# A change to a kernel

A Trainium2 kernel in raw Bass for eight cores. Each change is traced through the code before it is run; then its result is given, and at the end why.

## The inputs

From the reference program:

~~~python
kernel_name = 'mk_seq_postln_d1_jaxref_r8_698a29'
_drawn_inputs = setup_inputs
def setup_inputs(seed: int=0):
    np.random.seed(seed)
    _w = jnp.asarray
    def _L0_attn_setup():
        import jax, jax.numpy as jnp
        import numpy as np
        B, L = (4, 256)
        D_MODEL, D_INNER, D_STATE, DT_RANK, D_CONV = (128, 256, 16, 64, 4)
        key = jax.random.key(seed)
        ks = jax.random.split(key, 10)
        s = lambda k, shape, sc: jax.random.normal(k, shape, dtype=jnp.float32) * sc
        return {'x': s(ks[0], (B, L, D_MODEL), 1.0), 'W_in': s(ks[1], (2 * D_INNER, D_MODEL), D_MODEL ** (-0.5)), 'conv_w': s(ks[2], (D_INNER, D_CONV), D_CONV ** (-0.5)), 'conv_b': s(ks[3], (D_INNER,), 0.02), 'A_log': jnp.log(jnp.arange(1, D_STATE + 1, dtype=jnp.float32)), 'D': jnp.ones((D_INNER,), dtype=jnp.float32), 'W_x': s(ks[4], (DT_RANK + 2 * D_STATE, D_INNER), D_INNER ** (-0.5)), 'W_dt': s(ks[5], (D_INNER, DT_RANK), DT_RANK ** (-0.5)), 'b_dt': s(ks[6], (D_INNER,), 0.02) - 4.0, 'W_out': s(ks[7], (D_MODEL, D_INNER), D_INNER ** (-0.5))}
    _L0_attn_in = _L0_attn_setup()
    def _L0_ffn_setup():
        import jax, jax.numpy as jnp
        import numpy as np
        E = 8
        K = 2
        D = 128
        P = 512
        key = jax.random.key(seed)
        ks = jax.random.split(key, 8)
        s = lambda fan_in: 1.0 / np.sqrt(fan_in)
        x = jax.random.normal(ks[0], (2, 256, D), dtype=jnp.float32)
        W1 = jax.random.normal(ks[1], (E, D, P), dtype=jnp.float32) * s(D)
        b1 = jax.random.normal(ks[2], (E, P), dtype=jnp.float32) * 0.01
        W2 = jax.random.normal(ks[3], (E, P, D), dtype=jnp.float32) * s(P)
        b2 = jax.random.normal(ks[4], (E, D), dtype=jnp.float32) * 0.01
        Wr = jax.random.normal(ks[5], (D, E), dtype=jnp.float32) * s(D)
        br = jax.random.normal(ks[6], (E,), dtype=jnp.float32) * 0.01
        return {'x': x, 'W1': W1, 'b1': b1, 'W2': W2, 'b2': b2, 'Wr': Wr, 'br': br}
    _L0_ffn_in = _L0_ffn_setup()
    _d = {'L0_attn_x': _L0_attn_in['x'], 'L0_attn_W_in': _L0_attn_in['W_in'], 'L0_attn_conv_w': _L0_attn_in['conv_w'], 'L0_attn_conv_b': _L0_attn_in['conv_b'], 'L0_attn_A_log': _L0_attn_in['A_log'], 'L0_attn_D': _L0_attn_in['D'], 'L0_attn_W_x': _L0_attn_in['W_x'], 'L0_attn_W_dt': _L0_attn_in['W_dt'], 'L0_attn_b_dt': _L0_attn_in['b_dt'], 'L0_attn_W_out': _L0_attn_in['W_out'], 'L0_ffn_W1': _L0_ffn_in['W1'], 'L0_ffn_b1': _L0_ffn_in['b1'], 'L0_ffn_W2': _L0_ffn_in['W2'], 'L0_ffn_b2': _L0_ffn_in['b2'], 'L0_ffn_Wr': _L0_ffn_in['Wr'], 'L0_ffn_br': _L0_ffn_in['br']}
    _x0 = _d['L0_attn_x']
    _d['L0_attn_x'] = jax.random.normal(jax.random.fold_in(jax.random.key(seed), 1), (4, 1024, 128), dtype=_x0.dtype)
    del _x0
    return _d
def setup_inputs(seed=0):
    import zlib
    import numpy as np
    out = dict(_drawn_inputs(seed))
    spreads = {'L0_attn_D': (1.0, 0.2)}
    factors = {'L0_attn_b_dt': 64.0,
     'L0_ffn_b1': 8.0,
     'L0_ffn_b2': 8.0,
     'L0_attn_W_x': 8.0,
     'L0_attn_W_dt': 8.0,
     'L0_attn_A_log': 8.0}
    for name, (base, spread) in spreads.items():
        noise = np.random.default_rng([zlib.crc32(name.encode()), seed]).standard_normal(out[name].shape)
        drawn = base * np.exp(spread * noise) if base else spread * noise
        out[name] = jnp.asarray(drawn.astype(out[name].dtype))
    for name, factor in factors.items():
        out[name] = (out[name] * factor).astype(out[name].dtype)
    return out
~~~

## The kernel

This version passes the check below. Parts that the changes do not touch are left out, as marked.

~~~python
from contextlib import ExitStack
import numpy as np
import concourse.bass as bass
# ... lines 4 to 19 stand in the diff
    DI = wdt_in.shape[1]
    DH = DI // P
    RK = wdt_in.shape[0] - 1
    NS = (P - RK) // 4
    NE, PF = 2 * w1_in.shape[0], w1_in.shape[3]
    NC = PF // P
    TILES = HALF // P
    CHUNKS = 2
    TC = HALF // CHUNKS
    NT = TC // P
    TAPS = 4
# ... lines 31 to 38 left out
    NP = NS // 2
    PAIRS = CHUNKS * NP
    EF_RING, ABAR_RING, RING = 5, 6, 2
    Q = P // 2
    DG = DI // Q
    PAIR = DG * TC
    EXPERTS_HELD = 4
    HIDDEN = EXPERTS_HELD * NC
# ... lines 47 to 51 left out
    def sb(name, shape, dt=F32, scope=ctx):
        return scope.enter_context(nc.sbuf_tensor(name, shape, dt))
    def ps(name, shape):
        return ctx.enter_context(nc.psum_tensor(name, shape, F32))
    def sem(name):
        return ctx.enter_context(nc.semaphore(name))
    with ctx:
        mats = sb("mats", [P, 2 * DH + 2, P])
        wx, wout, ident, later_t = mats[:, 0:DH], mats[:, DH:2 * DH], mats[:, 2 * DH], mats[:, 2 * DH + 1]
        ones = sb("ones", [P, P])
        select = sb("select", [P, 2 * NS, Q], F32R)
        fold, turn_pick, d_diag = sb("fold", [P, Q]), sb("turn_pick", [P, 2]), sb("d_diag", [P, DH, P])
        w_in = sb("w_in", [P, 2 * DI])
        wdt = sb("wdt", [RK + 1, DI])
        vec = sb("vec", [P, NV])
        conv_w = vec[:, at["conv_w"]].rearrange("p (h k) -> p h k", h=DH)
        conv_b, d_skip, b1, b2, wr, br, alog, flag = (
            vec[:, at[n]] for n in ("conv_b", "d", "b1", "b2", "wr", "br", "alog", "flag"))
        a_exp, a_neg = sb("a_exp", [P, NS + NP]), sb("a_neg", [P, NS + NP])
        wr_hi, wr_lo = sb("wr_hi", [P, NE], F32R), sb("wr_lo", [P, NE], F32R)
# ... lines 72 to 75 left out
        x_sb = sb("x_sb", [P, TOKENS])
        xs_m = sb("xs_m", [P, DH, HALF])
        gate = sb("gate", [P, DH, HALF])
        bc_parts = sb("bc_parts", [P, HALF], F32R)
        b_warm = sb("b_warm", [P, TILES, NS, 2])
        u_w = sb("u_w", [P, TILES, DI])
        dt_both, u_both = sb("dt_both", [P, DG, HALF]), sb("u_both", [P, DG, HALF])
        h = [sb(f"h{i}", [P, DG, TC]) for i in range(RING)]
        hc = [sb(f"hc{i}", [P, DG, TC]) for i in range(RING)]
# ... lines 85 to 101 left out
        w2 = sb("w2", [P, NE, NC, DM], scope=before_ctx)
        hidden = sb("hidden", [P, HIDDEN, TC], scope=before_ctx)
        ef_room = [sb(f"ef{i}", [P, PAIR], scope=before_ctx) for i in range(EF_RING)]
        abar = sb("abar", [P, ABAR_RING, PAIR], scope=before_ctx)
        before_ctx.close()
        w2_lo = sb("w2_lo", [P, NE, NC, DM], F32R)
        hidden_lo_ring = sb("hidden_lo", [P, HIDDEN, TC], F32R)
        w2_hi_room = [sb(f"w2_hi{i}", [P, PAIR], F32R) for i in range(EF_RING)]
# ... lines 110 to 127 stand in the diff
        dt_late = h[0][:].rearrange("p g t -> p (g t)")[:, 0:DI]
        warmup = ef_room[0][:]
        w2_hi = [w[:, 0:2 * PF].rearrange("p (e c d) -> p e c d", e=2, c=NC) for w in w2_hi_room[0:NE // 2]]
        hidden_hi = hidden_hi_room[:, 0:EXPERTS_HELD, 0:NC * TC].rearrange("p e (c t) -> p e c t", c=NC)
        hidden_of, hidden_lo = (ring[:].rearrange("p (e c) t -> p e c t", c=NC) for ring in (hidden, hidden_lo_ring))
# ... lines 133 to 142 stand in the diff
        ysum_bank = banks[6]
        wide = banks[4:6]
        y_of = [(banks[7], banks[1])[e % 2] for e in range(NE)] + [(banks[7], banks[1], banks[2], banks[3])[e % 4] for e in range(NE)]
        attn_bank = [(banks[7], banks[0])[c][:, 0:TC] for c in range(CHUNKS)]
        x1t_bank = [(banks[1], banks[2])[c][:, 0:TC] for c in range(CHUNKS)]
        score_bank = [(banks[7], banks[3])[c][:, 0:NT * NE] for c in range(CHUNKS)]
        route_bank = [(banks[1], banks[3])[c][0:NE, 0:TC] for c in range(CHUNKS)]
        sum_bank = [(banks[6], banks[0])[c][:, 0:TC] for c in range(CHUNKS)]
        route_dram = nc.dram_tensor("route_scratch", (CHUNKS, NE, TC), F32, kind="Internal").ap()
        w_xr_loaded, w_z_loaded = sem("w_xr_loaded"), sem("w_z_loaded")
# ... lines 153 to 160 stand in the diff
        xr_ready, conv_begun, conv_step, tail_step = sem("xr_ready"), sem("conv_begun"), sem("conv_step"), sem("tail_step")
        xs_ready, z_ready, gate_ready = sem("xs_ready"), sem("z_ready"), sem("gate_ready")
# ... lines 163 to 174 stand in the diff
        h0_copied, b_warm_cleared = sem("h0_copied"), sem("b_warm_cleared")
        ef_read = sem("ef_read")
        gated, attn_ready = sem("gated"), sem("attn_ready")
        ln1_step, ln1_pow, ln1_done = sem("ln1_step"), sem("ln1_pow"), sem("ln1_done")
        ln2_step, ln2_pow, ln2_done = sem("ln2_step"), sem("ln2_pow"), sem("ln2_done")
        x1t_ready, x1t_hi_done, x1t_lo_done = sem("x1t_ready"), sem("x1t_hi_done"), sem("x1t_lo_done")
        score_ready, router_step, router_exp, route_turned, route_copied = (
            sem("score_ready"), sem("router_step"), sem("router_exp"), sem("route_turned"), sem("route_copied"))
        route_stored = sem("route_stored")
        weight_loaded = [sem(f"weight_loaded{i}") for i in range(4)]
# ... lines 185 to 198 left out
        def hidden_room_free(engine, e, j):
            if e >= EXPERTS_HELD:
                engine.wait_ge(y_ready, NE + e - EXPERTS_HELD + 1)
            elif (e, j) == (0, 0):
# ... lines 203 to 207 left out
                engine.wait_ge(hidden_hi_dve, HI_ON_DVE.index((e, j)) + 1)
        def tokens(c):
# ... lines 210 to 217 stand in the diff
        @block.sync
        def _(sp):
            sp.dma_start(w_in[:, 0:DI], w_in_in[0]).then_inc(w_xr_loaded, 16)
            sp.dma_start(x_sb[:, 0:HALF], xt[0]).then_inc(xw_loaded, 16)
            sp.dma_start(x_sb[:, HALF:TOKENS], xt[1]).then_inc(xm_loaded, 16)
            sp.dma_start(mats[:], mats_in).then_inc(mats_loaded, 16)
            sp.dma_start(w_in[:, DI:2 * DI], w_in_in[1]).then_inc(w_z_loaded, 16)
# ... lines 225 to 254 stand in the diff
                sp.dma_start(route_dram[c], route_rows[:]).then_inc(route_stored, 16)
                sp.wait_ge(route_stored, 16 * (c + 1))
                for k in range(4):
                    if c > 0:
                        sp.wait_ge(y_taken, NE * (c - 1) + 2 * k + 2)
                    sp.dma_start(weight[:, 2 * k:2 * k + 2, :],
                                 route_dram[c, 2 * k:2 * k + 2].partition_broadcast(P)).then_inc(weight_loaded[k], 16)
                if c > 0:
                    sp.wait_ge(ln2_done, c)
# ... lines 264 to 270 left out
        def _(pool):
# ... lines 272 to 276 left out
            pool.memset(b_warm[:], 0.0).then_inc(b_warm_cleared, 1)
            def over_partitions(rows):
                return rows.unsqueeze(2).to_broadcast([P, 2 * NS, Q])
            pool.wait_ge(mats_loaded, 16)
            pool.tensor_tensor(select[:], over_partitions(ident[:, RK:RK + 2 * NS]), over_partitions(ident[:, RK + 2 * NS:P]),
                               ALU.add).then_inc(select_set, 1)
            def rest_of_w1(k):
                two = slice(2 * k, 2 * k + 2)
# ... lines 285 to 307 stand in the diff
                pool.tensor_tensor(r[:], v[:], minus_half[:], ALU.pow).then_inc(done, 1)
            def route_exp(c):
                pool.wait_ge(router_step, ROUTER_STEPS * c + 3)
                pool.tensor_tensor(e_below[:], euler[:], below[:], ALU.pow).then_inc(router_exp, 1)
            def add_expert(c, e):
# ... lines 313 to 315 left out
                pool.tensor_tensor(total[c % 2][:], total[c % 2][:], weighted[e % 2][:], ALU.add).then_inc(ffn_added, 1)
# ... lines 317 to 351 left out
        def _(act):
            act.dma_start(vec[:], vec_in).then_inc(vec_loaded, 16)
            act.preload_act_table(ACT.Silu)
            def conv_begin(k):
# ... lines 356 to 358 left out
                act.activation(dst[:, i, :], xr_bank[k], ACT.Identity, bias=conv_b[:, i:i + 1],
                               scale=conv_w[:, i, TAPS - 1:TAPS]).then_inc(conv_begun, 1)
            def silu_x(k):
                dst = xs_w if k < DH else xs_m[:]
                act.wait_ge(conv_step, (TAPS - 1) * (k + 1))
                act.activation(dst[:, k % DH, :], dst[:, k % DH, :], ACT.Silu).then_inc(xs_ready, 1)
            def round_w1(k):
                act.wait_ge(w1_loaded[k], 16)
                act.copy(w1_hi[:, 2 * k:2 * k + 2], w1_raw[:, 2 * k:2 * k + 2]).then_inc(w1_hi_done, 1)
# ... lines 368 to 433 stand in the diff
                elif n >= ABAR_RING:
                    act.wait_ge(scan_done, n - ABAR_RING + 1)
                act.activation(abar_of[n], dt_both[:, :, tokens(c)], ACT.Exp,
                               scale=a_neg[:, NS + k:NS + k + 1]).then_inc(abar_ready, 1)
            def copy_h0_rows(k):
                act.wait_ge(ef_read, 2 * k + 2)
                if k > 1:
                    act.wait_ge(h0_turned, k - 1)
                act.copy(h0_rows[k % 2][:], h0_rows_bank[k % 2]).then_inc(h0_copied, 1)
            def carry_out(k):
                act.wait_ge(scan_done, k + 1)
                act.copy(carry[1][:, k, :], h[k % RING][:, :, TC - 1]).then_inc(carried, 1)
            def carry_in(k):
# ... lines 447 to 475 stand in the diff
                    round_w1({4: 1, 6: 2, 7: 3}[k])
            for n in range(NP + 1, PAIRS - 2):
                decay(n)
                if n == NP + 1:
                    carry_out(NP - 1)
            decay(PAIRS - 2)
            decay(PAIRS - 1)
# ... lines 483 to 497 left out
            def gelus(c):
                for pair in range(NE * NC // 2):
# ... lines 500 to 503 left out
                    G, E = NE * NC // 2 * c + pair, NE * c + 2 * pair // NC
# ... lines 505 to 524 left out
        def _(dve):
# ... lines 526 to 537 left out
            def conv_taps(k):
                dst = xs_w if k < DH else xs_m[:]
                i = k % DH
                done = (TAPS - 1) * k
                dve.wait_ge(conv_begun, k + 1)
                if k >= DH:
                    dve.wait_ge(tail_step, (TAPS - 1) * DH)
                for back in range(1, TAPS):
                    tap = conv_w[:, i, TAPS - 1 - back:TAPS - back]
                    if back > 1:
                        dve.wait_ge(conv_step, done)
                    ins = dve.scalar_tensor_tensor(out=dst[:, i, back:HALF], in0=xr_bank[k][:, 0:HALF - back], scalar=tap,
# ... lines 550 to 628 stand in the diff
                    dve.wait_ge(carried, min(n - RING + 1, NP))
                for g in range(DG):
                    ins = dve.tensor_tensor_scan(h[n % RING][:, g], abar_of[n][:, g], drive[:, g],
                                                 carry[c][:, k, g:g + 1], ALU.mult, ALU.add)
                ins.then_inc(scan_done, 1)
# ... lines 634 to 710 left out
            def weigh(c, e):
                E = NE * c + e
# ... lines 713 to 738 left out
                statistics(c, attn_bank[c], stats, meanvar, vareps, ln1_step)
            def norm1_end(c):
# ... lines 741 to 746 stand in the diff
            gate_y(0)
            scan(8)
# ... lines 749 to 800 left out
        def _(pe):
# ... lines 802 to 806 left out
            for k in range(2 * DH):
                i, side = k % DH, k // DH
# ... lines 809 to 812 left out
            def gate_in(i):
                pe.matmul(z_bank[i], w_in[:, DI + i * P:DI + (i + 1) * P], x_sb[:, HALF:TOKENS], start=True,
                          stop=True).then_inc(z_ready, 1)
            def project_warm(i):
                pe.wait_ge(xs_ready, i + 1)
                return pe.matmul(xdbl_bank[0:RK, :], wx[:, i, 0:RK], xs_w[:, i, :], start=(i == 0), stop=(i == DH - 1))
# ... lines 819 to 836 stand in the diff
            for t in reversed(range(TILES)):
                ins = pe.matmul(vw_bank[:, t, :], dt_rank_w[:, t * P:(t + 1) * P], wdt[:], start=True, stop=True)
# ... lines 839 to 869 stand in the diff
                for i in range(DH):
                    pe.matmul(ysum_bank[:, i * TC:(i + 1) * TC], d_diag[:, i, :], xs_m[:, i, tokens(c)], start=(i == 0),
                              stop=False)
            def sum_pair(n):
                pe.wait_ge(hc_done, n + 1)
                for g in range(DG):
                    i, q = divmod(g, 2)
                    ins = pe.matmul(ysum_bank[q * Q:(q + 1) * Q, i * TC:(i + 1) * TC], fold[:], hc[n % RING][:, g, :],
                                    start=False, stop=(n % NP == NP - 1 and i == DH - 1))
                ins.then_inc(hc_summed, 1)
            def spread(bank, row, n, ready):
                c = n // NP
                pe.matmul(bank, select[RK:P, row:row + 2].rearrange("p r q -> p (r q)"),
# ... lines 883 to 891 stand in the diff
            def rows_of_c(n):
                pe.wait_ge(drive_done, n + 1)
                if n > 0:
                    pe.wait_ge(hc_done, n)
                spread(c_rows, NS + 2 * (n % NP), n, c_ready)
# ... lines 897 to 900 left out
            def start_state(s):
# ... lines 902 to 904 left out
                if s == 0:
                    pe.wait_ge(warm_copied, 2)
# ... lines 907 to 913 stand in the diff
            def turn_states(k):
                if k == 0:
                    pe.wait_ge(picks_set, 2)
                pe.wait_ge(h0_copied, k + 1)
                for g in range(DG):
                    for j in range(2):
                        ins = pe.matmul(h0_turn_bank[k % 2][j * Q:(j + 1) * Q, g:g + 1], h0_rows[k % 2][:, g * Q:(g + 1) * Q],
                                        turn_pick[:, j:j + 1], start=True, stop=True)
                ins.then_inc(h0_turned, 1)
# ... lines 923 to 930 left out
            def out_projection(c):
                pe.wait_ge(gated, c + 1)
                for t in range(NT):
                    for i in range(DH):
                        ins = pe.matmul(attn_bank[c][:, t * P:(t + 1) * P], gated_y[:, i, t * P:(t + 1) * P], wout[:, i, :],
                                        start=False, stop=(t == NT - 1 and i == DH - 1))
                ins.then_inc(attn_ready, 1)
            def x1_turn(c):
                pe.wait_ge(ln1_done, c + 1)
                for t in range(NT):
                    ins = pe.transpose(x1t_bank[c][:, t * P:(t + 1) * P], x1[:, c * NT + t, :], ident)
# ... lines 942 to 948 left out
            def scores(c):
# ... lines 950 to 952 left out
                for t in range(NT):
                    w = slice(t * P, (t + 1) * P)
                    ins = split_product(score_bank[c][:, t * NE:(t + 1) * NE], x1t_hi[:, w], x1t_lo[:, w], wr_hi[:], wr_lo[:])
                ins.then_inc(score_ready, 1)
            def first_layer(c, e):
                for k in range(0, NC, 2):
                    G = (NE * NC * c + NC * e + k) // 2
                    if c == 0 and e % 2 == 0 and k == 0:
                        pe.wait_ge(w1_split, e // 2 + 1)
# ... lines 962 to 968 stand in the diff
                        w = slice((k + j) * P, (k + j + 1) * P)
                        ins = split_product(wide[G % 2][:, j * TC:(j + 1) * TC], w1_hi[:, e, w], w1_lo[:, e, w], x1t_hi[:],
                                            x1t_lo[:], rhs_lo_ready=(x1t_lo_done, c + 1) if e + k + j == 0 else None)
                    ins.then_inc(w1_ready, 1)
            def second_layer(c, e):
                E = NE * c + e
# ... lines 975 to 986 left out
                if c > 0:
                    pe.wait_ge(w2_split, e // 2 + 1)
                    for k in range(NC):
                        if k % 2 == 0:
                            half = e, k // 2
# ... lines 992 to 995 left out
                        i, hi, lo = e % (EXPERTS_HELD), w2_hi[e // 2][:, e % 2, k, :], w2_lo[:, e, k, :]
                        ins = split_product(y_of[E][:, 0:TC], hi, lo, hidden_hi[:, i, k], hidden_lo[:, i, k], k == 0, k == NC - 1)
# ... lines 998 to 1102 left out
    half = length // 2
# ... lines 1104 to 1120 left out
        np.eye(P, dtype=np.float32)[:, None], np.tri(P, k=-1, dtype=np.float32)[:, None]], axis=1)
    in_parts = lambda w, n: w.reshape(w.shape[0], n, -1).transpose(1, 0, 2)
    w1 = np.asarray(inputs["L0_ffn_W1"])
    w2 = np.asarray(inputs["L0_ffn_W2"])
# ... lines 1125 to 1133 left out
    for core in range(CORES):
# ... lines 1135 to 1151 left out
~~~

## The check

Each version is built for the chip and then run in the instruction-level simulator with its race detector on. The run must end, and the outputs must be finite and agree with the reference within bounds. A version can fail by a data race, a semaphore race, a deadlock, NaN or inf, wrong values, a read of memory that it has not written, or a refusal by the build. The simulator fills memory that was never written with NaN and refuses most reads of bytes that still belong to an earlier tile.

## Change 1, to the kernel above

~~~diff
--- before.py
+++ after.py
@@ -4,16 +4,12 @@
 from concourse import mybir
 F32 = mybir.dt.float32
 F32R = mybir.dt.float32r
-U8 = mybir.dt.uint8
 ALU = mybir.AluOpType
 ACT = mybir.ActivationFunctionType
 AX_X = mybir.AxisListType.X
 CORES = 8
 P = 128
 EPS = 1e-5
-LOG1P_SMALL = 2.0 ** -8
-EXP_CAP = 40.0
-EXP_LN = "natural_log_exp_and_others"
 def mamba_moe_half(nc, xt, w_in_in, mats_in, wdt_in, vec_in, w1_in, w2_in, out):
     DM, HALF = xt.shape[1:]
     TOKENS = 2 * HALF
@@ -110,18 +106,13 @@
         hidden_hi_room = sb("hidden_hi", [P, ABAR_RING, PAIR], F32R)
         ef = [e[:].rearrange("p (c d) -> p c d", c=TILES) for e in ef_room]
         w1_raw = hidden[:].rearrange("p a b -> p (a b)").rearrange("p (e f) -> p e f", e=NE)
-        w2_flat = w2[:].rearrange("p e c d -> p (e c d)")
         weight_flat = weight[:].rearrange("p e t -> p (e t)")
         WIDE = DH * HALF
         xs_w = weight_flat[:, 0:WIDE].rearrange("p (h t) -> p h t", h=DH)
         dt_w = weight_flat[:, WIDE:2 * WIDE].rearrange("p (c d) -> p c d", c=TILES)
-        dt_m, u_m = (w2_flat[:, i * WIDE:(i + 1) * WIDE].rearrange("p (h t) -> p h t", h=DH) for i in range(2))
-        abar_flat = abar[:].rearrange("p n r -> p (n r)")
-        e_w, l_w, p_w, e_m, l_m, p_m = (abar_flat[:, i * WIDE:(i + 1) * WIDE] for i in range(6))
         h_flat, hc_flat = (ring[1][:].rearrange("p g t -> p (g t)") for ring in (h, hc))
-        small_w, small_m = (h_flat[:, i * WIDE // 4:(i + 1) * WIDE // 4].bitcast(U8) for i in range(2))
+        dt_m = h_flat.rearrange("p (i t) -> p i t", i=DH)
         dt_rank_w, dt_rank_m = (hc_flat[0:RK + 1, i * HALF:(i + 1) * HALF] for i in range(2))
-        bc_low = hc[0][RK + 2 * NS:P].rearrange("p g t -> p (g t)")[:, 0:HALF]
         def by_group(flat):
             return flat.rearrange("p (g t) -> p g t", g=DG)
         abar_of = [by_group(abar[:, n % ABAR_RING]) for n in range(PAIRS - 1)] + [by_group(ef_room[-1][:])]
@@ -133,10 +124,10 @@
         A, B, C = ps("A", [P, 1024]), ps("B", [P, 1024]), ps("C", [P, 1024])
         bank6, bank7 = ps("bank6", [P, 512]), ps("bank7", [P, 512])
         banks = [A[:, 0:512], A[:, 512:1024], B[:, 0:512], B[:, 512:1024], C[:, 0:512], C[:, 512:1024], bank6[:], bank7[:]]
-        xr_bank, z_bank, xdbl_bank = banks[0:4], (banks[7], banks[4]), banks[6]
+        xr_bank, z_bank, xdbl_bank = banks[0:4], (banks[5], banks[4]), banks[6]
         bw_bank = banks[7][:, 0:TILES * NS].rearrange("p (c s) -> p c s", c=TILES)
-        vw_bank, vm_bank = A[:].rearrange("p (c d) -> p c d", c=TILES), banks[2:4]
-        xst_bank = later_bank = C[:].rearrange("p (c d) -> p c d", c=TILES)
+        xst_bank, vm_bank = A[:].rearrange("p (c d) -> p c d", c=TILES), [b.rearrange("p (i t) -> p i t", i=DH) for b in banks[2:4]]
+        vw_bank = later_bank = C[:].rearrange("p (c d) -> p c d", c=TILES)
         b_rows, c_rows, drive = banks[0][:, 0:TC], banks[0][:, TC:2 * TC], by_group(B[:])
         h0_turn_bank = [banks[i][:, DI:DI + DG] for i in (7, 1)]
         h0_rows_bank = [banks[i][:, 0:DI] for i in (7, 1)]
@@ -153,8 +144,8 @@
         xw_loaded, xm_loaded, vec_loaded = sem("xw_loaded"), sem("xm_loaded"), sem("vec_loaded")
         mats_loaded, wdt_loaded, w1_loaded = sem("mats_loaded"), sem("wdt_loaded"), [sem(f"w1_loaded{i}") for i in range(4)]
         w2_loaded = sem("w2_loaded")
-        dt_crossed, u_crossed, dt_own, u_own = sem("dt_crossed"), [sem(f"u_crossed{c}") for c in range(CHUNKS)], sem("dt_own"), sem("u_own")
-        dt_own_moved, u_own_moved = sem("dt_own_moved"), sem("u_own_moved")
+        dt_crossed, u_crossed = ([sem(f"{n}_crossed{c}") for c in range(CHUNKS)] for n in ("dt", "u"))
+        dt_own, u_own, dt_own_moved = sem("dt_own"), [sem(f"u_own{c}") for c in range(CHUNKS)], sem("dt_own_moved")
         warmup_set, dve_set, pool_set, wr_split, select_set, picks_set, d_diag_ready, h0_cleared = (
             sem("warmup_set"), sem("dve_set"), sem("pool_set"), sem("wr_split"), sem("select_set"), sem("picks_set"),
             sem("d_diag_ready"), sem("h0_cleared"))
@@ -163,12 +154,10 @@
         xdbl_w_ready, b_warm_ready, warm_copied = sem("xdbl_w_ready"), sem("b_warm_ready"), sem("warm_copied")
         xdbl_m_ready, main_copied, bc_ready = sem("xdbl_m_ready"), sem("main_copied"), sem("bc_ready")
         v_w_ready, v_m_ready, xst_ready = sem("v_w_ready"), sem("v_m_ready"), sem("xst_ready")
-        abs_done, exp_done, ln_done, soft_step = (
-            [sem(f"{n}_{side}") for side in ("w", "m")] for n in ("abs_done", "exp_done", "ln_done", "soft_step"))
-        xst_copied, late_summed = sem("xst_copied"), sem("late_summed")
-        dt_w_ready, dt_m_ready, u_w_ready, u_m_ready = sem("dt_w_ready"), sem("dt_m_ready"), sem("u_w_ready"), sem("u_m_ready")
+        late_summed, bc_rounded = sem("late_summed"), sem("bc_rounded")
+        dt_w_ready, dt_m_ready, u_w_ready = sem("dt_w_ready"), sem("dt_m_ready"), sem("u_w_ready")
         a_exp_ready, a_ready, later_ready = sem("a_exp_ready"), sem("a_ready"), sem("later_ready")
-        e_ready, f_pool, h0_turned = sem("e_ready"), sem("f_pool"), sem("h0_turned")
+        e_ready, f_dve, f_pool, h0_turned = sem("e_ready"), sem("f_dve"), sem("f_pool"), sem("h0_turned")
         carry_ready, carried = sem("carry_ready"), sem("carried")
         abar_ready, b_ready, c_ready = sem("abar_ready"), sem("b_ready"), sem("c_ready")
         drive_done, scan_done, hc_done, hc_summed = sem("drive_done"), sem("scan_done"), sem("hc_done"), sem("hc_summed")
@@ -210,8 +199,10 @@
             return slice(c * TC, (c + 1) * TC)
         def tiles(c):
             return slice(c * NT, (c + 1) * NT)
-        def columns(i):
-            return slice(i * WIDE // 2, (i + 1) * WIDE // 2)
+        LATE, EARLY = slice(TILES // 2, TILES), slice(0, TILES // 2)
+        BY_DVE = 2
+        def half_of_channels(j):
+            return slice(j * Q, (j + 1) * Q)
         def over_groups(rows):
             return rows.unsqueeze(1).to_broadcast([P, DG, TC])
         block = ctx.enter_context(nc.Block())
@@ -225,30 +216,23 @@
             sp.dma_start(wdt[:], wdt_in).then_inc(wdt_loaded, 16)
             for k in range(4):
                 sp.dma_start(w1_raw[:, 2 * k:2 * k + 2], w1_in[k]).then_inc(w1_loaded[k], 16)
-            def half_of_channels(j):
-                return slice(j * Q, (j + 1) * Q)
-            for k in range(DH):
-                i = DH - 1 - k
-                sp.wait_ge(dt_m_ready, k + 1)
+            def cross_dt(c):
+                sp.wait_ge(dt_m_ready, c + 1)
                 for j in range(2):
-                    sp.dma_start(dt_both[half_of_channels(j), 2 * i + 1 - j, :], dt_m[half_of_channels(1 - j), i, :]).then_inc(dt_crossed, 16)
-            for c in range(CHUNKS):
-                sp.wait_ge(u_m_ready, c + 1)
+                    sp.dma_start(dt_both[half_of_channels(1 - j), j::2, tokens(c)],
+                                 dt_m[half_of_channels(j), :, tokens(c)]).then_inc(dt_crossed[c], 16)
+            def cross_u(c):
                 for j in range(2):
-                    sp.dma_start(u_both[half_of_channels(j), 1 - j::2, tokens(c)],
-                                 u_m[half_of_channels(1 - j), :, tokens(c)]).then_inc(u_crossed[c], 16)
+                    sp.wait_ge(u_own[c], j + 1)
+                    sp.dma_start(u_both[half_of_channels(1 - j), j::2, tokens(c)],
+                                 u_both[half_of_channels(j), j::2, tokens(c)]).then_inc(u_crossed[c], 16)
+            cross_dt(0)
+            cross_u(0)
+            cross_dt(1)
             for j in range(2):
                 sp.dma_start(dt_both[half_of_channels(j), j::2, tokens(1)],
                              dt_m[half_of_channels(j), :, tokens(1)]).then_inc(dt_own_moved, 16)
-                sp.dma_start(u_both[half_of_channels(j), j::2, tokens(1)],
-                             u_m[half_of_channels(j), :, tokens(1)]).then_inc(u_own_moved, 16)
-            sp.wait_ge(dt_crossed, 16 * 2 * DH)
-            sp.wait_ge(dt_own, 2)
-            sp.wait_ge(u_own, 2)
-            for c in range(CHUNKS):
-                sp.wait_ge(u_crossed[c], 16 * 2)
-            sp.wait_ge(dt_own_moved, 16 * 2)
-            sp.wait_ge(u_own_moved, 16 * 2)
+            cross_u(1)
             sp.dma_start(w2[:], w2_in).then_inc(w2_loaded, 16)
             for c in range(CHUNKS):
                 sp.wait_ge(route_copied, c + 1)
@@ -285,23 +269,9 @@
                 pool.wait_ge(w1_hi_done, k + 1)
                 pool.tensor_tensor(w1_lo[:, two], w1_raw[:, two], w1_hi[:, two].bitcast(F32), ALU.subtract).then_inc(w1_split, 1)
             rest_of_w1(0)
-            pool.wait_ge(dt_w_ready, 1)
-            pool.tensor_tensor(dt_late, dt_w[:, TILES - 2], dt_w[:, TILES - 1], ALU.add).then_inc(late_summed, 1)
-            late, early = slice(TILES // 2, TILES), slice(0, TILES // 2)
-            for k, half in enumerate((late, early)):
-                pool.wait_ge(xst_copied, 1)
-                pool.wait_ge(dt_w_ready, k + 1)
-                pool.tensor_tensor(u_w[:, half], dt_w[:, half], u_w[:, half], ALU.mult).then_inc(u_w_ready, 1)
-            lo = bc_parts[RK + 2 * NS:P, :]
-            pool.wait_ge(main_copied, 3)
             pool.wait_ge(u_w_ready, 2)
-            pool.tensor_tensor(lo, bc_low, lo.bitcast(F32), ALU.subtract).then_inc(bc_ready, 1)
-            pool.wait_ge(bc_ready, 1)
-            for k, half in enumerate((late, early)):
-                pool.wait_ge(e_ready, k + 1)
-                pool.tensor_tensor(ef[0][:, half], ef[0][:, half], u_w[:, half], ALU.mult).then_inc(f_pool, 1)
-            for s in range(1, NS):
-                pool.wait_ge(e_ready, s + 2)
+            for s in range(BY_DVE, NS):
+                pool.wait_ge(e_ready, s + BY_DVE + 1)
                 pool.tensor_tensor(ef[s % EF_RING][:], ef[s % EF_RING][:], u_w[:], ALU.mult).then_inc(f_pool, 1)
             def power(step, value, done, v, r):
                 pool.wait_ge(step, value)
@@ -368,66 +338,46 @@
             def gate_z(i):
                 act.wait_ge(z_ready, i + 1)
                 act.activation(gate[:, i, :], z_bank[i], ACT.Silu).then_inc(gate_ready, 1)
-            def soft_exp_w(k):
-                w = columns(1 - k)
-                act.wait_ge(abs_done[0], k + 1)
-                act.activation(e_w[:, w], e_w[:, w], ACT.Softplus).then_inc(exp_done[0], 1)
-            def soft_ln_w(k):
-                w = columns(1 - k)
-                act.wait_ge(exp_done[0], k + 1)
-                act.activation(l_w[:, w], e_w[:, w], ACT.Ln, bias=1.0).then_inc(ln_done[0], 1)
+            def d_row(i):
+                act.wait_ge(mats_loaded, 16)
+                act.activation(d_diag[:, i, :], ident, ACT.Copy, scale=d_skip[:, i:i + 1]).then_inc(d_diag_ready, 1)
             act.wait_ge(vec_loaded, 16)
+            act.copy(wr_hi[:], wr).then_inc(wr_split, 1)
             conv_begin(0)
             conv_begin(1)
             conv_begin(2)
+            d_row(0)
             silu_x(0)
             conv_begin(3)
             gate_z(0)
+            d_row(1)
             silu_x(1)
             gate_z(1)
             act.wait_ge(xdbl_w_ready, 1)
             act.copy(dt_rank_w[0:RK, :], xdbl_bank[0:RK, :]).then_inc(warm_copied, 1)
             round_w1(0)
-            act.wait_ge(xst_ready, 1)
-            act.copy(u_w[:], xst_bank).then_inc(xst_copied, 1)
             silu_x(2)
-            act.copy(wr_hi[:], wr).then_inc(wr_split, 1)
             silu_x(3)
             act.preload_act_table(ACT.Softplus)
-            soft_exp_w(0)
-            soft_exp_w(1)
             act.wait_ge(xdbl_m_ready, 1)
             act.copy(dt_rank_m[0:RK, :], xdbl_bank[0:RK, :]).then_inc(main_copied, 1)
-            soft_ln_w(0)
-            soft_ln_w(1)
+            for k, half in enumerate((LATE, EARLY)):
+                act.wait_ge(v_w_ready, k + 1)
+                act.activation(dt_w[:, half], vw_bank[:, half], ACT.Softplus).then_inc(dt_w_ready, 1)
+            for c in range(CHUNKS):
+                act.wait_ge(v_m_ready, c + 1)
+                act.activation(dt_m[:, :, tokens(c)], vm_bank[c], ACT.Softplus).then_inc(dt_m_ready, 1)
+            act.preload_act_table(ACT.Exp)
             act.activation(a_exp[:], alog, ACT.Exp).then_inc(a_exp_ready, 1)
-            act.wait_ge(b_warm_ready, 1)
-            act.wait_ge(b_warm_cleared, 1)
-            for j in range(2):
-                ins = act.copy(b_warm[:, :, j::2, j], bw_bank[:, :, j::2])
-            ins.then_inc(warm_copied, 1)
-            for k in range(2):
-                act.wait_ge(v_m_ready, k + 1)
-                act.activation(e_m[:, columns(1 - k)], vm_bank[1 - k], ACT.Abs).then_inc(abs_done[1], 1)
-            for k in range(2):
-                w = columns(1 - k)
-                act.wait_ge(abs_done[1], k + 1)
-                act.wait_ge(dt_w_ready, k + 1)
-                act.activation(A[:, w], e_m[:, w], ACT.Exp, scale=-1.0).then_inc(exp_done[1], 1)
-                act.wait_ge(exp_done[1], k + 1)
-                act.activation(l_m[:, w], A[:, w], ACT.Ln, bias=1.0).then_inc(ln_done[1], 1)
-            act.copy(bc_parts[RK:P, :], xdbl_bank[RK:P, :]).then_inc(main_copied, 1)
-            act.copy(bc_low, xdbl_bank[RK + 2 * NS:P, :]).then_inc(main_copied, 1)
-            act.wait_ge(mats_loaded, 16)
-            for i in range(DH):
-                act.activation(d_diag[:, i, :], ident, ACT.Copy, scale=d_skip[:, i:i + 1]).then_inc(d_diag_ready, 1)
+            act.wait_ge(a_exp_ready, 1)
+            act.activation(a_neg[:], a_exp[:], ACT.Copy, scale=-1.0).then_inc(a_ready, 1)
             def decay_to_end(s):
                 if s >= EF_RING:
                     act.wait_ge(ef_read, s - EF_RING + 1)
                 act.activation(ef[s % EF_RING][:], later_bank, ACT.Exp, scale=a_neg[:, s:s + 1]).then_inc(e_ready, 1)
             def decay(n):
                 c, k = divmod(n, NP)
-                act.wait_ge(dt_crossed, 16 * 2 * DH)
+                act.wait_ge(dt_crossed[c], 16 * 2)
                 act.wait_ge(*((dt_own, 2) if c == 0 else (dt_own_moved, 16 * 2)))
                 if n == PAIRS - 1:
                     act.wait_ge(ef_read, NS)
@@ -447,29 +397,26 @@
                 act.wait_ge(h0_turned, k + 1)
                 act.activation(carry[0][:, k, :], h0_turn_bank[k % 2], ACT.Copy, scale=flag[:, 0:1]).then_inc(carry_ready, 1)
             act.wait_ge(a_ready, 1)
-            for k, half in enumerate((slice(TILES // 2, TILES), slice(0, TILES // 2))):
-                act.wait_ge(later_ready, k + 1)
-                act.activation(ef[0][:, half], later_bank[:, half], ACT.Exp, scale=a_neg[:, 0:1]).then_inc(e_ready, 1)
-            def copy_own(whole, both, ready, value, done):
-                act.wait_ge(ready, value)
-                for j in range(2):
-                    p = slice(j * Q, (j + 1) * Q)
-                    act.copy(both[p, j::2, tokens(0)], whole[p, :, tokens(0)]).then_inc(done, 1)
+            for s in range(BY_DVE):
+                for k, half in enumerate((LATE, EARLY)):
+                    act.wait_ge(later_ready, k + 1)
+                    act.activation(ef[s][:, half], later_bank[:, half], ACT.Exp, scale=a_neg[:, s:s + 1]).then_inc(e_ready, 1)
             AHEAD = 4
-            decay_to_end(1)
             decay_to_end(2)
-            copy_own(dt_m, dt_both, dt_m_ready, 2, dt_own)
-            copy_own(u_m, u_both, u_m_ready, 1, u_own)
-            decay_to_end(3)
-            decay(0)
             for k in range(NP):
                 copy_h0_rows(k)
-                if 2 * k + AHEAD < NS:
+                if k == 0:
+                    decay(0)
+                elif 2 * k + AHEAD < NS:
                     decay_to_end(2 * k + AHEAD)
                 carry_in(k)
+                if k == 0:
+                    decay_to_end(3)
                 decay(k + 1)
                 if k > 0:
                     carry_out(k - 1)
+                if k == 0:
+                    decay_to_end(AHEAD)
                 if 2 * k + AHEAD + 1 < NS:
                     decay_to_end(2 * k + AHEAD + 1)
                 if k in (4, 6, 7):
@@ -550,79 +497,69 @@
                                                    in1=dst[:, i, back:HALF], op0=ALU.mult, op1=ALU.add)
                     ins.then_inc(conv_step, 1)
                     done += 1
-            def soft_begin_w(k):
-                w = columns(1 - k)
-                dve.wait_ge(v_w_ready, k + 1)
-                dve.tensor_scalar(e_w[:, w], A[:, w], EXP_CAP, None, ALU.min).then_inc(abs_done[0], 1)
+            dve.wait_ge(wr_split, 1)
+            dve.tensor_tensor(wr_lo[:], wr, wr_hi[:].bitcast(F32), ALU.subtract).then_inc(wr_split, 1)
             conv_taps(0)
             conv_taps(1)
             conv_tails()
             conv_taps(2)
             conv_taps(3)
-            soft_begin_w(0)
             dve.wait_ge(mats_loaded, 16)
             dve.tensor_tensor(fold[:], ident[:, 0:Q], ident[:, Q:P], ALU.add).then_inc(picks_set, 1)
             dve.tensor_reduce(turn_pick[:], ident.rearrange("p (t r) -> p r t", t=TILES)[:, 0:2, :], AX_X, ALU.add).then_inc(picks_set, 1)
-            soft_begin_w(1)
-            dve.wait_ge(wr_split, 1)
-            dve.tensor_tensor(wr_lo[:], wr, wr_hi[:].bitcast(F32), ALU.subtract).then_inc(wr_split, 1)
-            def softplus(side, bank, e, log, poly, curve, small, dt, done):
-                def begin(k):
-                    w = columns(1 - k)
-                    dve.wait_ge(exp_done[side], k + 1)
-                    if side:
-                        dve.wait_ge(ln_done[side], k + 1)
-                    dve.tensor_scalar(poly[:, w], e[:, w], -0.5, 1.0, ALU.mult, ALU.add).then_inc(soft_step[side], 1)
-                    dve.tensor_scalar(small[:, w], e[:, w], LOG1P_SMALL, None, ALU.is_lt).then_inc(soft_step[side], 1)
-                def square(k, stepped):
-                    w = columns(1 - k)
-                    dve.wait_ge(soft_step[side], stepped)
-                    dve.tensor_tensor(curve[:, w], poly[:, w], e[:, w], ALU.mult).then_inc(soft_step[side], 1)
-                def mend(k, stepped):
-                    w = columns(1 - k)
-                    dve.wait_ge(soft_step[side], stepped)
-                    dve.wait_ge(ln_done[side], k + 1)
-                    dve.copy_predicated(log[:, w], small[:, w], curve[:, w]).then_inc(soft_step[side], 1)
-                def add(k, stepped):
-                    w = columns(1 - k)
-                    dve.wait_ge(soft_step[side], stepped)
-                    if side == 0:
-                        dve.tensor_tensor(dt[:, w], bank[:, w], log[:, w], ALU.max).then_inc(done, 1)
-                    else:
-                        dve.scalar_tensor_tensor(out=dt[:, w], in0=bank[:, w], scalar=0.0, in1=log[:, w], op0=ALU.max,
-                                                 op1=ALU.add).then_inc(done, 1)
-                begin(0)
-                square(0, 2)
-                begin(1)
-                mend(0, 3)
-                square(1, 5)
-                add(0, 6)
-                mend(1, 7)
-                add(1, 8)
-            dt_w_flat, dt_m_flat = weight_flat[:, WIDE:2 * WIDE], w2_flat[:, 0:WIDE]
-            softplus(0, A[:], e_w, l_w, p_w, p_w, small_w, dt_w_flat, dt_w_ready)
+            dve.wait_ge(b_warm_ready, 1)
+            dve.wait_ge(b_warm_cleared, 1)
+            for j in range(2):
+                ins = dve.tensor_copy(b_warm[:, :, j::2, j], bw_bank[:, :, j::2])
+            ins.then_inc(warm_copied, 1)
             dve.wait_ge(warm_copied, 2)
             dve.memset(h0_rows_bank[0], 0.0).then_inc(h0_cleared, 1)
-            dve.wait_ge(a_exp_ready, 1)
-            dve.tensor_scalar(a_neg[:], a_exp[:], -1.0, None, ALU.mult).then_inc(a_ready, 1)
-            softplus(1, B[:], A[:], l_m, p_m, A[:], small_m, dt_m_flat, dt_m_ready)
-            dve.wait_ge(dt_m_ready, 2)
-            dve.wait_ge(xs_ready, 2 * DH)
+            lo = slice(RK + 2 * NS, P)
+            dve.wait_ge(xdbl_m_ready, 1)
+            dve.tensor_copy(bc_parts[RK:P, :], xdbl_bank[RK:P, :]).then_inc(bc_rounded, 1)
+            dve.wait_ge(bc_rounded, 1)
+            dve.tensor_tensor(bc_parts[lo, :], xdbl_bank[lo, :], bc_parts[lo, :].bitcast(F32), ALU.subtract).then_inc(bc_ready, 1)
+            def u_of_warm(k, half):
+                dve.wait_ge(dt_w_ready, k + 1)
+                dve.tensor_tensor(u_w[:, half], xst_bank[:, half], dt_w[:, half], ALU.mult).then_inc(u_w_ready, 1)
+            def u_of_main(c):
+                dve.wait_ge(dt_m_ready, c + 1)
+                dve.wait_ge(xs_ready, 2 * DH)
+                for j in range(2):
+                    p = half_of_channels(j)
+                    dve.tensor_tensor(u_both[p, j::2, tokens(c)], dt_m[p, :, tokens(c)], xs_m[p, :, tokens(c)],
+                                      ALU.mult).then_inc(u_own[c], 1)
+            dve.wait_ge(dt_w_ready, 1)
+            dve.tensor_tensor(dt_late, dt_w[:, TILES - 2], dt_w[:, TILES - 1], ALU.add).then_inc(late_summed, 1)
+            dve.wait_ge(xst_ready, 1)
+            u_of_warm(0, LATE)
+            dve.wait_ge(u_w_ready, 1)
             dve.memset(h0_rows_bank[1], 0.0).then_inc(h0_cleared, 1)
-            for c in range(CHUNKS):
-                dve.tensor_tensor(u_m[:, :, tokens(c)], dt_m[:, :, tokens(c)], xs_m[:, :, tokens(c)], ALU.mult).then_inc(u_m_ready, 1)
+            u_of_main(0)
+            u_of_warm(1, EARLY)
+            for j in range(2):
+                p = half_of_channels(j)
+                dve.tensor_copy(dt_both[p, j::2, tokens(0)], dt_m[p, :, tokens(0)]).then_inc(dt_own, 1)
+            for s in range(BY_DVE):
+                for k, half in enumerate((LATE, EARLY)):
+                    dve.wait_ge(e_ready, 2 * s + k + 1)
+                    dve.wait_ge(u_w_ready, k + 1)
+                    dve.tensor_tensor(ef[s][:, half], ef[s][:, half], u_w[:, half], ALU.mult).then_inc(f_dve, 1)
             def drive_in(n):
                 c = n // NP
                 if n > 0:
                     dve.wait_ge(scan_done, n)
                 dve.wait_ge(u_crossed[c], 16 * 2)
-                dve.wait_ge(*((u_own, 2) if c == 0 else (u_own_moved, 16 * 2)))
+                dve.wait_ge(u_own[c], 2)
                 dve.wait_ge(b_ready, n + 1)
                 dve.tensor_tensor(drive, u_both[:, :, tokens(c)], over_groups(b_rows), ALU.mult).then_inc(drive_done, 1)
             def scan(n):
                 c, k = divmod(n, NP)
                 dve.wait_ge(drive_done, n + 1)
                 dve.wait_ge(abar_ready, n + 1)
+                if n == 1:
+                    dve.wait_ge(dt_crossed[1], 16 * 2)
+                    dve.wait_ge(dt_own_moved, 16 * 2)
                 dve.wait_ge(*((carry_ready, k + 1) if c == 0 else (carried, k + 1)))
                 if n >= RING:
                     dve.wait_ge(hc_done, n - RING + 1)
@@ -741,6 +678,8 @@
                 normalise(c, attn_bank[c], ln1_pow, meanvar, rstd, ln1_done)
             for n in range(NP):
                 drive_in(n)
+                if n == 0:
+                    u_of_main(1)
                 scan(n)
                 times_c(n)
             drive_in(8)
@@ -819,18 +758,24 @@
             def project_main(i):
                 pe.wait_ge(xs_ready, DH + i + 1)
                 return pe.matmul(xdbl_bank, wx[:, i, :], xs_m[:, i, :], start=(i == 0), stop=(i == DH - 1))
+            def b_of_warm(i):
+                for t in range(TILES):
+                    ins = pe.matmul(bw_bank[:, t, :], xs_w[:, i, t * P:(t + 1) * P], wx[:, i, RK:RK + NS],
+                                    start=(i == 0 and t == 0), stop=(i == DH - 1 and t == TILES - 1))
+                return ins
             pe.wait_ge(w_z_loaded, 16)
             gate_in(0)
+            gate_in(1)
             pe.wait_ge(mats_loaded, 16)
             project_warm(0)
-            gate_in(1)
+            b_of_warm(0)
             project_warm(1).then_inc(xdbl_w_ready, 1)
-            pe.wait_ge(gate_ready, DH)
+            pe.wait_ge(tail_step, (TAPS - 1) * DH)
             for t in range(TILES):
                 for i in range(DH):
                     ins = pe.transpose(xst_bank[:, t, i * P:(i + 1) * P], xs_w[:, i, t * P:(t + 1) * P], ident)
             ins.then_inc(xst_ready, 1)
-            pe.wait_ge(tail_step, (TAPS - 1) * DH)
+            pe.wait_ge(gate_ready, DH)
             pe.wait_ge(warm_copied, 1)
             pe.wait_ge(dve_set, 1)
             pe.wait_ge(wdt_loaded, 16)
@@ -839,31 +784,27 @@
                 if t % 2 == 0:
                     ins.then_inc(v_w_ready, 1)
             project_main(0)
-            pe.matmul(banks[7], ident, x_sb[:, 0:512], start=True, stop=True)
+            b_of_warm(1).then_inc(b_warm_ready, 1)
             project_main(1).then_inc(xdbl_m_ready, 1)
-            for t in range(TILES):
-                for i in range(DH):
-                    ins = pe.matmul(bw_bank[:, t, :], xs_w[:, i, t * P:(t + 1) * P], wx[:, i, RK:RK + NS], start=(i == 0),
-                                    stop=(i == DH - 1))
-            ins.then_inc(b_warm_ready, 1)
             pe.wait_ge(main_copied, 1)
             pe.wait_ge(conv_step, (TAPS - 1) * 2 * DH)
-            for i in reversed(range(DH)):
-                pe.matmul(vm_bank[i], wdt[:, i * P:(i + 1) * P], dt_rank_m[:], start=True, stop=True).then_inc(v_m_ready, 1)
-            pe.wait_ge(xst_copied, 1)
+            for c in range(CHUNKS):
+                for i in range(DH):
+                    ins = pe.matmul(vm_bank[c][:, i, :], wdt[:, i * P:(i + 1) * P], dt_rank_m[:, tokens(c)], start=True, stop=True)
+                ins.then_inc(v_m_ready, 1)
             pe.wait_ge(dt_w_ready, 1)
             pe.matmul(later_bank[:, 3, :], later_t, dt_w[:, 3, :], start=True, stop=True)
             pe.matmul(later_bank[:, 2, :], ones[:], dt_w[:, 3, :], start=True, stop=False)
             pe.matmul(later_bank[:, 2, :], later_t, dt_w[:, 2, :], start=False, stop=True).then_inc(later_ready, 1)
             pe.wait_ge(late_summed, 1)
+            pe.wait_ge(dt_w_ready, 2)
             pe.matmul(later_bank[:, 0:2, :], ones[:], dt_late.unsqueeze(1).to_broadcast([P, 2, DI]), start=True, stop=False)
-            pe.wait_ge(dt_w_ready, 2)
             pe.matmul(later_bank[:, 1, :], later_t, dt_w[:, 1, :], start=False, stop=False)
             pe.matmul(later_bank[:, 0, :], ones[:], dt_w[:, 1, :], start=False, stop=False)
             pe.matmul(later_bank[:, 0, :], later_t, dt_w[:, 0, :], start=False, stop=True).then_inc(later_ready, 1)
             def skip_in(c):
                 if c == 0:
-                    pe.wait_ge(main_copied, 3)
+                    pe.wait_ge(bc_ready, 1)
                     pe.wait_ge(d_diag_ready, DH)
                 else:
                     pe.wait_ge(gated, c)
@@ -883,9 +824,8 @@
                           bc_parts[RK:P, tokens(c)], start=True, stop=True).then_inc(ready, 1)
             def rows_of_b(n):
                 if n == 0:
-                    pe.wait_ge(bc_ready, 1)
                     pe.wait_ge(select_set, 1)
-                    pe.wait_ge(dt_m_ready, 2)
+                    pe.wait_ge(u_w_ready, 2)
                 else:
                     pe.wait_ge(drive_done, n)
                 spread(b_rows, 2 * (n % NP), n, b_ready)
@@ -907,7 +847,7 @@
                 if j == 0 and k < 2:
                     pe.wait_ge(h0_cleared, k + 1)
                 for t in reversed(range(TILES)):
-                    pe.wait_ge(f_pool, s + 2 if s > 0 else TILES // 2 - t // 2)
+                    pe.wait_ge(*((f_dve, 2 * s + TILES // 2 - t // 2) if s < BY_DVE else (f_pool, s - BY_DVE + 1)))
                     ins = pe.matmul(h0_rows_bank[k % 2][32 * t:32 * t + 2], b_warm[:, t, s, :],
                                     ef[s % EF_RING][:, t, :], start=(j == 0), stop=(j == 1))
                 ins.then_inc(ef_read, 1)
@@ -962,7 +902,7 @@
                     if e + k == 0:
                         pe.wait_ge(x1t_hi_done, c + 1)
                     if G == 0:
-                        pe.wait_ge(e_ready, NS + 1)
+                        pe.wait_ge(e_ready, NS + BY_DVE)
                     if G >= 2:
                         pe.wait_ge(gelu_done, G - 1)
                     for j in range(2):
~~~

### Trace

1. Hunks in order.
- Constants `U8`, `LOG1P_SMALL`, `EXP_CAP`, `EXP_LN` go.
- Aliases: `dt_m` moves from `w2` to `h[1]`. The `abar` temporaries, `u_m`, `small_*` and `bc_low` go.
- Banks: `z_bank` = (5, 4), `xst_bank` = A (0, 1), `vw_bank` = `later_bank` = C (4, 5), `vm_bank` = 2 and 3, one per chunk.
- Semaphores: `dt_crossed` and `u_own` per chunk; new `bc_rounded`, `f_dve`.
- SP: per-chunk crossings; `u` crosses from `u_both` itself.
- Pool: keeps only the products for s = 2..15.
- ACT: direct Softplus, `d_row`, `a_neg`; reordered `decay_to_end`.
- DVE: `b_warm` and `bc_parts` copies, `u_of_warm`, `u_of_main`, `dt_own`, `ef` for s = 0, 1.
- PE: split `b_of_warm`, new order and waits.

2. Bank 5/4. `gate_in` writes them and ACT reads them. PE waits `gate_ready, DH` before the first `vw_bank` matmul. For t = 3, 2 it writes bank 5, then increments `v_w_ready`; t = 1, 0 write bank 4 while ACT reads bank 5. `later_bank[:, 3]` and `[:, 2]` wait `dt_w_ready, 1`, and `[:, 0:2]` now waits 2. No shared bank is live on two engines.

3. Banks 0 and 1. Do the transposes overwrite `xr_bank[0:2]` too early? PE waits `tail_step` 6, which DVE raises after `conv_taps(0)` and `(1)`; those waited `conv_begun`, so ACT's reads are over. The `xs_w` halves are ready because `project_warm(1)` waited `xs_ready` 2 on PE. Transposes t = 2, 3 lie in bank 1, and `u_of_warm(0, LATE)` reads that. The `memset` of `h0_rows_bank[1]` follows `dve.wait_ge(u_w_ready, 1)`. Bank 0 holds t = 0, 1, read by `u_of_warm(1, EARLY)`; `rows_of_b(0)` writes bank 0 only after `u_w_ready` 2. Closed.

4. Bank 7 accumulation. `start=(i == 0 and t == 0)` fires once. By the Trainium skill's PSUM page, that first matmul clears the written-bits of the whole bank over its quadrants, so t = 1..3 overwrite in their own columns, and i = 1 adds. Does another start hit bank 7 in between? The dummy `pe.matmul(banks[7], ident, ...)` is removed, and `z_bank` no longer uses bank 7. The sums survive. DVE copies after `b_warm_ready`, and its memset follows `warm_copied` 2.

5. `warm_copied` now has two incrementing engines. Can DVE's increment meet PE's wait for 1? DVE waits `b_warm_ready`, which PE raises in `b_of_warm(1)`, after that wait. The order is fixed, so there is no semaphore race.

6. Bank 6. After `xdbl_m_ready` ACT copies rows 0:64 while DVE reads rows 64:128, possibly together. RK + 4·NS = 128, with the DVE lower slice at `RK + 2 * NS`; RK = 64 and NS = 16 from the inputs. The rows are quadrants 0–1 against 2–3, and the PSUM page states that different quadrants of a bank may be accessed at once. The subtraction has one PSUM and one SBUF input, both starting at partition 96, and waits `bc_rounded`. `skip_in(0)` waits `bc_ready`; ACT's read was covered by `main_copied` 1.

7. `rows_of_b(0)` loses its `bc_ready` wait. Could it read unready `bc_parts`? Its `u_w_ready, 2` increment comes from DVE's `u_of_warm(1)`, behind the subtraction on DVE's FIFO. Closed without knowing where `skip_in(0)` stands.

8. `drive` is all of B, so banks 2 and 3. The wait `dt_m_ready, 2` left `rows_of_b`, and `drive_in(0)` precedes `u_of_main(1)`. Could ACT still be reading `vm_bank[1]` (bank 3)? Before `drive_in(0)` DVE waits `e_ready` 1..4. ACT issues those Exps after both main Softplus instructions; ScalarE is strict FIFO. Bank 3 has been read by then. For the earlier side, PE waits `conv_step` 12 before writing banks 2 and 3.

9. `dt_m` in `h[1]`: 2·512 = 1024 columns, equal to 4·256. `scan(1)` is the first to overwrite it. Readers: crossing chunk 0, covered by `decay(0)` waiting `dt_crossed[0]` 32 and then `abar_ready`; crossing chunk 1 and own-move, by the two new waits at `n == 1`; `u_of_main(0)`, `u_of_main(1)` and the `dt_own` copies, earlier on DVE than `scan(0)`, whose `scan_done` 1 DVE waits for in `drive_in(1)`. `dt_late` in `h[0]` is read by PE before `later_ready` 2; `decay(0)` follows it on ACT, and `scan(0)` waits `abar_ready`. Closed.

10. Crossing indices. Old: half j, group 2i+1−j, from half 1−j. New with j swapped: half 1−j, groups `j::2`, from half j. These are the same places. `cross_u` reads own-half groups `j::2` after `u_own[c] >= j + 1` and writes the other half, disjoint. Each chunk semaphore reaches 32 and is waited at 32, so partial counts cannot pass. `drive_in(8)` waits `u_crossed[1]` and `u_own[1]`.

11. Counts. `e_ready`: s = 0 gives 1, 2; s = 1 gives 3, 4; s = 2 gives 5 = s + 3; s = 15 gives 18 = `NS + BY_DVE`. `f_dve`: t = 3, 2 wait 2s+1, t = 1, 0 wait 2s+2, matching LATE then EARLY. `f_pool`: s = 2 waits 1, s = 15 waits 14. The ring: s = 5 waits `ef_read` 1. All agree.

12. Deadlock question. DVE's wait for `b_warm_ready` needs `xs_ready` 3, hence `conv_taps(2)`, earlier on DVE. PE's `main_copied` 1 comes from ACT before its Softplus waits. SP's `cross_u(1)` waits on `u_of_main(1)`, which sits behind `drive_in(0)`; that needs `u_crossed[0]`, earlier on SP. `scan(1)` needs `dt_own_moved`, issued before `cross_u(1)`. No cycle there.

13. ACT now issues `decay_to_end(3)` only after `carry_in(0)`, which waits `h0_turned` 1. `copy_h0_rows(0)` needs only `ef_read` 2, that is s = 0 and 1, which DVE supplies. A hang would need PE to run `start_state(3)` before `turn_states(0)`; that order is in lines left out. The printed lines show no such order.

14. Values. Softplus is computed directly into `dt_w` and `dt_m`, which is the function wanted, on an ACT function the passing text already names. `b_dt` near −256 makes most results underflow to 0, which is finite. `a_neg` = −`a_exp` via Copy, after waiting `a_exp_ready`. `F32R` writes on DVE are plain copies and subtracts.

15. Remaining. `w2` no longer holds temporaries, so its load needs none of the removed waits. `wr_split` still goes ACT then DVE. `d_row` waits `mats_loaded`, and PE waits `d_diag_ready` 2.

16. Nothing printed fails. The riskiest access is `drive_in(0)` over bank 3, closed by DVE's `e_ready` waits behind ACT's FIFO. The residue is PE's unseen order around `turn_states(0)`, and the simultaneous reads of bank 6 in different quadrants. The forecast is a pass.

Verdict before the run: it passes the check (chance of passing: 77 in 100).

### Result

The version passed the check. It also gave the right result on a Trainium2 chip.

## Why change 1 passed

A near version failed with a data race:

~~~text
PsumBankConflict: PSUM bank conflict (core 0): PE WRITE(C) and the earlier Activation READ(C) both use PSUM bank 4, partitions 0-31, and nothing orders them: the earlier instruction is Activation instruction #19 and engine PE is only synchronized with Activation instructions through #18.
Prior Instruction I-247 : ACT Activation wait:S[v_w_ready]>=2 out=[dt.float32@weight_set+1024:[[2048, 128], [1, 512]]] in=[dt.float32@C_set:[[1024, 128], [1, 512]], 0, 1, 0] func=ActivationFunctionType.Softplus  update:S[dt_w_ready]++1
[cut]
~~~

From that version to this one:

~~~diff
--- before.py
+++ after.py
@@ -558,4 +558,7 @@
                 dve.wait_ge(drive_done, n + 1)
                 dve.wait_ge(abar_ready, n + 1)
+                if n == 1:
+                    dve.wait_ge(dt_crossed[1], 16 * 2)
+                    dve.wait_ge(dt_own_moved, 16 * 2)
                 dve.wait_ge(*((carry_ready, k + 1) if c == 0 else (carried, k + 1)))
                 if n >= RING:
@@ -795,6 +798,6 @@
             pe.matmul(later_bank[:, 2, :], later_t, dt_w[:, 2, :], start=False, stop=True).then_inc(later_ready, 1)
             pe.wait_ge(late_summed, 1)
+            pe.wait_ge(dt_w_ready, 2)
             pe.matmul(later_bank[:, 0:2, :], ones[:], dt_late.unsqueeze(1).to_broadcast([P, 2, DI]), start=True, stop=False)
-            pe.wait_ge(dt_w_ready, 2)
             pe.matmul(later_bank[:, 1, :], later_t, dt_w[:, 1, :], start=False, stop=False)
             pe.matmul(later_bank[:, 0, :], ones[:], dt_w[:, 1, :], start=False, stop=False)
~~~

The easiest place to break is the shared tensor C: `vw_bank = later_bank = C[...]`, so the sums over later tokens overwrite the banks from which ACT reads the Softplus inputs. PE writes `later_bank[:, 0:2, :]` into bank 4, which holds t = 0 and 1. ACT's EARLY Softplus reads the same bank and raises `dt_w_ready` to 2.

`pe.wait_ge(dt_w_ready, 2)` now stands in front of that matmul. In the near version it stood one line later. There PE had only `dt_w_ready` 1 and `late_summed`, and `late_summed` itself needs only `dt_w_ready` 1. The message shows the result: a PE write and the Softplus read that updates `dt_w_ready` share bank 4 unordered. The rule is in the message and on the PSUM page of the Trainium skill: two engines on one bank and quadrant must be ordered.

The other differing lines guard `dt_m`, which lives in `h[1]`. `scan(1)` overwrites it, so it waits `dt_crossed[1]` 32 and `dt_own_moved` 32, the DMAs that still read chunk 1. The near version lacked these two waits as well, but its printed message stops at the bank conflict, so no run shown here tests them alone.

The trace in hindsight. The forecast was right. Step 2 decided it: it placed the EARLY half in bank 4 and found the `dt_w_ready` 2 wait in front of `later_bank[:, 0:2]`. Step 9 found the two waits of `scan(1)`. The near run confirms the first; the second remains supported by the code alone.

Step 16 calls `drive_in(0)` over bank 3 the riskiest access; the near run points to bank 4 under `later_bank`.

Step 13 rested on left-out lines for PE's order around `turn_states(0)`; the pass settles that doubt. The pass and the chip run also settle the simultaneous reads of bank 6 in different quadrants for this kernel. Recounted, `e_ready` ends at 18, `f_pool` at 14 and `f_dve` at 4, as used in step 11.

To carry over. When one PSUM tensor takes over a bank that another engine still reads, check that the wait for the last read of that bank stands before the first matmul into it, not before a later one.
